# A change to a kernel

A Trainium2 kernel in raw Bass. Each change is traced through the code before it is run; then its result is given, and at the end why.

## The inputs

The reference program's inputs, by name, type and shape:

~~~text
x: float32 [4, 96, 32, 32]
L0_conv_weight: float32 [96, 96, 96]
L0_conv_bias: float32 [96]
L0_conv_mask: float32 [96, 96, 96]
L1_conv_in_proj_w: float32 [384, 96]
L1_conv_conv_w: float32 [192, 1, 3, 3]
L1_conv_conv_b: float32 [192]
L1_conv_x_proj_w: float32 [4, 38, 192]
L1_conv_dt_proj_w: float32 [4, 192, 6]
L1_conv_dt_proj_b: float32 [4, 192]
L1_conv_A_log: float32 [4, 192, 16]
L1_conv_Ds: float32 [4, 192]
L1_conv_ln_g: float32 [192]
L1_conv_ln_b: float32 [192]
L1_conv_c1_w: float32 [384, 192, 1, 1]
L1_conv_c1_b: float32 [384]
L1_conv_bn1_g: float32 [384]
L1_conv_bn1_b: float32 [384]
L1_conv_bn1_m: float32 [384]
L1_conv_bn1_v: float32 [384]
L1_conv_c2_w: float32 [384, 1, 3, 3]
L1_conv_c2_b: float32 [384]
L1_conv_bn2_g: float32 [384]
L1_conv_bn2_b: float32 [384]
L1_conv_bn2_m: float32 [384]
L1_conv_bn2_v: float32 [384]
L1_conv_c3_w: float32 [96, 384, 1, 1]
L1_conv_c3_b: float32 [96]
L1_conv_se1_w: float32 [48, 96]
L1_conv_se1_b: float32 [48]
L1_conv_se2_w: float32 [96, 48]
L1_conv_se2_b: float32 [96]
L2_attn_Wqkv: float32 [96, 288]
L2_attn_bqkv: float32 [288]
L2_attn_Wff: float32 [96, 96]
L2_attn_bff: float32 [96]
L2_ffn_W1: float32 [384, 96]
L2_ffn_b1: float32 [384]
L2_ffn_W2: float32 [96, 384]
L2_ffn_b2: float32 [96]
L3_attn_Wqkv: float32 [96, 288]
L3_attn_bqkv: float32 [288]
L3_attn_Wff: float32 [96, 96]
L3_attn_bff: float32 [96]
L3_ffn_W1: float32 [384, 96]
L3_ffn_b1: float32 [384]
L3_ffn_W2: float32 [96, 384]
L3_ffn_b2: float32 [96]
~~~

## The kernel

This version passes the check below. Parts that the changes do not touch are left out, as marked.

~~~python
from contextlib import ExitStack
import numpy as np
import concourse.bass as bass
from concourse import mybir
ALU = mybir.AluOpType
ACT = mybir.ActivationFunctionType
F32 = mybir.dt.float32
I32 = mybir.dt.int32
BF16 = mybir.dt.bfloat16
F16 = mybir.dt.float16
F8 = mybir.dt.float8e5
AX = mybir.AxisListType.X
NB, C, HW = 4, 96, 32
L = HW * HW
HL = L // 2
PW = HW + 2
E, R, N, K = 192, 6, 16, 4
EB = E - 128
Q = 32
HID = 4 * C
NH, D = 6, C // 6
CH = 128
NCH = L // CH
NT = 6
GN_EPS, LN_EPS, BN_EPS, PHI_EPS = 1e-5, 1e-5, 1e-5, 1e-12
# ... lines 26 to 30 left out
PAIRS = [(OFF01[t], 0, 1, t) for t in range(8)] + [(OFF2[t], 3, 2, 8 + t) for t in range(16)] \
    + [(DIAG[j][t], j, j, 24 + t) for j in range(3) for t in range(5)]
NPAIR = len(PAIRS)
NSEL = 29
# ... lines 35 to 40 left out
    for t, (rows, _, _, _) in enumerate(PAIRS):
# ... lines 42 to 70 left out
CONSTS = [
# ... lines 72 to 75 left out
EVENTS = """setup_w setup_dma pair_dma x_in out_dma setup pair_sym pad_zero
# ... lines 77 to 83 left out
 a2_mean a2_xc a2_sq a2_var a2_rs a2_xn kv2 q2 kvs2 vk2 vkm2 m12 m1s2 att2 ao2
# ... lines 85 to 92 stand in the diff
        def sb(name, shape, dt=F32):
            return ctx.enter_context(nc.sbuf_tensor(name, shape, dt))
        ev = {n: ctx.enter_context(nc.semaphore(n)) for n in EVENTS}
        pa = ctx.enter_context(nc.psum_tensor("pa", [128, L], F32))
        pb = ctx.enter_context(nc.psum_tensor("pb", [128, L], F32))
        pc = ctx.enter_context(nc.psum_tensor("pc", [128, L], F32))
        px = ctx.enter_context(nc.psum_tensor("px", [128, L], F32))
        ps3 = [pa, pb, pc]
# ... lines 101 to 103 left out
        KC = {n: sb(n, [shape[0], shape[1]], BF16 if n == "k_sel" else dt) for n, shape, dt in CONSTS}
# ... lines 105 to 109 left out
        derived = sb("derived", [128, 64])
        tiny = sb("tiny", [128, 64])
# ... lines 112 to 115 left out
        x0 = sb("x0", [C, L])
        pad0 = sb("pad0", [C, PW * PW])
        rep = sb("rep", [128, 4 * L])
        pooled = sb("pooled", [C, L])
        split = sb("split", [C, 3 * L], BF16)
        pp = sb("pp", [128, 2 * HL])
        xa = sb("xa", [C, L])
        xb = sb("xb", [C, L])
        z = sb("z", [128, 2 * L])
        V = sb("V", [128, NT * L])
        Y = sb("Y", [128, NT * L])
        T = sb("T", [128, 2 * L])
        TMP = sb("TMP", [128, 9 * L])
        def wait_alone(engine, sem, value):
            with engine.register() as reg:
# ... lines 131 to 136 stand in the diff
            o = COLS[name] + i
            return cols[base:base + rows, o:o + 1]
# ... lines 139 to 147 left out
        D_TMP = 32
        def dcol(i, rows=128):
            return derived[0:rows, i:i + 1]
        pads1 = TMP[:, 0:2 * PW * PW].rearrange("p (t h w) -> p t h w", t=2, w=PW)
        pads2 = TMP[:, 0:3 * PW * PW].rearrange("p (t h w) -> p t h w", t=3, w=PW)
# ... lines 153 to 155 left out
        x8 = row(V, 2, C).bitcast(F8)[:, 0:L]
        h16 = [row(Y, m).bitcast(F16)[:, 0:L] for m in range(3)]
# ... lines 158 to 163 stand in the diff
            for n in W:
                sp.dma_start(W[n][:, :], w[n][:, :]).then_inc(ev["setup_w"], 16)
            for n, _, _ in CONSTS:
                dst = rep[0:C, 0:NSEL * 128] if n == "k_sel" else KC[n][:, :]
                sp.dma_start(dst, k[n][:, :]).then_inc(ev["setup_w"], 16)
            for i in (2, 3):
                sp.dma_start(bkv[i][:, :], w[f"b_kv{i}"].broadcast_to([128, 4 * C])).then_inc(ev["setup_w"], 16)
                sp.dma_start(xa[:, (i - 2) * HID:(i - 1) * HID], w[f"w_1_{i}"][:, :]).then_inc(ev["setup_w"], 16)
                sp.dma_start(row(z, 0)[:, (i - 2) * 3 * C:(i - 1) * 3 * C], w[f"w_2_{i}"][:, :]).then_inc(ev["setup_w"], 16)
            n = NPAIR * C
# ... lines 174 to 204 stand in the diff
                        pe.wait_ge(ev["rep_sb"], s * 4 + j)
                    for h in range(2):
# ... lines 207 to 212 stand in the diff
                    for t in range(NPAIR + 1):
                        n = h * NPAIR + t
                        if t < NPAIR:
                            _, _, blk, sel = PAIRS[t]
                            if t:
                                pe.wait_ge(ev["pair_pp"], s * 2 * NPAIR + n)
                            mm(px[:, HL:L], KC["k_sel"][:, sel * 128:(sel + 1) * 128],
                               split[:, blk * L + h * HL:blk * L + (h + 1) * HL], start=True, stop=True).then_inc(ev["pair_bc"], 1)
                        if t:
                            pe.wait_ge(ev["pair_pp"], s * 2 * NPAIR + n)
                            if t == 1 and h:
# ... lines 224 to 238 stand in the diff
                    for h in range(2):
                        cs = slice(h * HL, (h + 1) * HL)
                        mm(ps3[t][:, cs], W["w_xp"][:, t * 128:(t + 1) * 128], xiA[:, cs], start=True, stop=False)
# ... lines 242 to 247 stand in the diff
                    if j >= 3:
                        pe.wait_ge(ev["dt_x"], s * NT + j - 2)
                    p = ps3[j % 3]
                    for h in range(2):
                        cs = slice(h * HL, (h + 1) * HL)
                        if j < K:
                            last = mm(p[:, cs], W["w_dt"][Q * j:Q * j + Q, 0:128], T[Q * j:Q * j + Q, cs], start=True, stop=True)
                        else:
                            for b in range(2):
                                d = 2 * (j - K) + b
# ... lines 258 to 263 stand in the diff
                vt = [TMP[:, i * 896:(i + 1) * 896] for i in range(2)]
                gt = [TMP[:, 1792 + i * 512:1792 + (i + 1) * 512] for i in range(2)]
                hs = [TMP[:, 2816 + i * E:2816 + (i + 1) * E] for i in range(2)]
                def turn(c):
                    cs = slice(c * CH, (c + 1) * CH)
# ... lines 269 to 320 left out
            def layer1_out(s):
                pe.wait_ge(ev["comb"], s + 1)
# ... lines 323 to 328 stand in the diff
                    cs = slice(h * HL, (h + 1) * HL)
# ... lines 330 to 341 stand in the diff
                        cs = slice(h * HL, (h + 1) * HL)
                        mm(ps3[m][:, cs], W["w_c1"][:, m * 128:(m + 1) * 128], row(V, 0)[:, cs], start=True, stop=False)
# ... lines 344 to 362 stand in the diff
                    last = mm(pc[0:C, h * HL:(h + 1) * HL], wq[:, 0:C], xn[:, h * HL:(h + 1) * HL], start=True, stop=True)
                last.then_inc(ev[f"q{i}"], 1)
                for c in range(NCH):
# ... lines 366 to 401 stand in the diff
                    flat_scan(s)
                    pe.sem_inc(ev["s_bc"], NT * N)
                with pe.Else():
# ... lines 405 to 453 stand in the diff
                act.wait_ge(ev["xi_done"], s * 2 + 2)
                lo, hi = TMP[0:64, 4 * L:5 * L], TMP[64:128, 4 * L:5 * L]
                fn(V[0:64, 4 * L:5 * L], lo, ACT.Copy).then_inc(ev["xs_act"], 1)
                fn(V[64:128, 4 * L:5 * L], hi[:, ::-1], ACT.Copy).then_inc(ev["xs_act"], 1)
                fn(flip_img(V[0:64, 5 * L:6 * L]), img(lo), ACT.Copy).then_inc(ev["xs_act"], 1)
                fn(flip_img(V[64:128, 5 * L:6 * L])[:, ::-1, ::-1], img(hi), ACT.Copy).then_inc(ev["xs_act"], 1)
# ... lines 460 to 465 stand in the diff
                        act.wait_ge(ev["dt_t2"], s * NT + j - 1)
                    u = row(TMP, 2 + j % 2)
                    fn(u, ps3[j % 3][:, :], ACT.Abs, bias=col("dt_b", j)).then_inc(ev["dt_abs"], 1)
                    fn(row(TMP, j % 2), ps3[j % 3][:, :], ACT.Identity, bias=col("dt_b", j)).then_inc(ev["dt_x"], 1)
# ... lines 470 to 475 stand in the diff
                def out(c):
                    act.wait_ge(ev["f_y"], s * NCH + c + 1)
                    fn(Y[:, :].rearrange("p (j l) -> p j l", j=NT)[:, :, c * CH:(c + 1) * CH],
                       pc[:, 0:NT * CH].rearrange("p (j l) -> p j l", j=NT), ACT.Copy).then_inc(ev["f_yo"], 1)
# ... lines 480 to 487 left out
            def full_scan(s):
                for j in range(NT):
                    with act.Fori(0, N) as n:
                        at = s * NT * N + j * N + n
                        act.wait_ge(ev["s_sel"], at + 1)
                        fn(row(TMP, 1), row(Y, j), ACT.Exp, scale=tiny[:, 12:13])
# ... lines 494 to 541 stand in the diff
                    flat_scan(s)
                    act.sem_inc(ev["s_act"], NT * N)
                with act.Else():
# ... lines 545 to 580 stand in the diff
                own(v.tensor_scalar(sq, sq, 0.5, 1.5, mul, add), s)
                own(v.tensor_tensor(sq, sq, row(Y, 4, C), mul), s, out.dtype == F8)
                if out.dtype == F8:
                    v.tensor_tensor(out, row(V, 0, C), sq, mul, saturate=False).then_inc(ev[g + "_xn"], 1)
# ... lines 585 to 608 stand in the diff
                        n = h * NPAIR + t
                        dve.wait_ge(ev["pair_bc"], s * 2 * NPAIR + n + 1)
                        if n >= 2:
                            dve.wait_ge(ev["pair_mm"], s * 2 * NPAIR + n - 1)
# ... lines 613 to 624 stand in the diff
                        ins = v.tensor_scalar(img(acc), src, col(*w(t)), None, mul)
                    else:
# ... lines 627 to 638 stand in the diff
                                           row(TMP, 6 + i), add, mul).then_inc(ev["xi_done"], 1)
# ... lines 640 to 645 stand in the diff
                    if j >= 2:
                        dve.wait_ge(ev["dt_y"], s * NT + j - 1)
                    own(v.tensor_scalar(t, u, 1.0, -1.0, add, add), s)
                    own(v.tensor_tensor(t, u, t, sub), s)
                    v.scalar_tensor_tensor(t, x, 0.0, t, ALU.max, add).then_inc(ev["dt_t2"], 1)
# ... lines 651 to 656 stand in the diff
                dve.wait_ge(ev["dec_tr"], s + 1)
                own(v.reduce_max(flag_f[0:1, 0:1], pa[0:1, 0:128], AX), s)
                own(v.tensor_scalar(flag_f[0:1, 1:2], flag_f[0:1, 0:1], FLAT, None, ALU.is_lt), s)
                v.tensor_copy(flag_i[0:1, 0:1], flag_f[0:1, 1:2]).then_inc(ev["flag"], 1)
# ... lines 661 to 713 left out
            def layer1_out(s):
# ... lines 715 to 717 left out
                t1, t2, ysA, tB, ysB = (row(V, i) for i in range(5))
                own(v.tensor_tensor(t1, y[0], y[1][:, ::-1], add), s)
                own(v.tensor_tensor(img(t2), flip_img(y[2]), flip_img(y[3])[:, ::-1, ::-1], add), s)
# ... lines 721 to 746 stand in the diff
                own(v.tensor_scalar(tiny[0:C, 11:12], tiny[0:C, 11:12], 1.0, None, add), s)
                dve.wait_ge(ev["xb_free"], s + 1)
# ... lines 749 to 778 stand in the diff
            for i, n in enumerate(("bn1_v", "bn2_v")):
# ... lines 780 to 814 left out
            for i, m in ((0, wsym), (1, Y)):
                m3 = m[:, 0:n].rearrange("p (t o) -> p t o", o=C)
                use = KC["k_use"][:, i * NPAIR:(i + 1) * NPAIR].rearrange("p (t a) -> p t a", a=1).broadcast_to([128, NPAIR, C])
# ... lines 818 to 827 stand in the diff
# ... lines 828 to 832 left out
                with dve.Else():
# ... lines 834 to 844 stand in the diff
            pool.wait_ge(ev["setup"], 1)
            with pool.Fori(0, NB) as s:
                g.memset(TMP[:, 0:2 * PW * PW], 0.0).then_inc(ev["pad_zero"], 1)
# ... lines 848 to 873 left out
class Chain:
    def __init__(self, engine, sem, per, wait_alone):
        self.engine, self.sem, self.per, self.wait_alone, self.k, self.base = engine, sem, per, wait_alone, 0, 0
    def k0(self, ins):
        ins.then_inc(self.sem, 1)
        self.base += 1
        self.engine.wait_ge(self.sem, self.base)
    def start(self):
        self.k = 0
    def __call__(self, ins, s, alone=False):
        ins.then_inc(self.sem, 1)
        self.k += 1
        wait = self.wait_alone if alone else type(self.engine).wait_ge
        wait(self.engine, self.sem, s * self.per + (self.base + self.k))
    def end(self):
        assert self.k == self.per, (self.k, self.per)
# ... lines 890 to 894 left out
    dst = out.rearrange("p (w h) -> p h w", h=HW)
# ... lines 896 to 905 left out
    for rows, _, _, m in PAIRS:
        for q, (_, ds) in enumerate(rows):
            for r, d in enumerate(ds):
                sel[d % Q::Q, m, Q * q + r] = 1.0
    rep = np.zeros((C, 4, 128), f)
# ... lines 911 to 975 left out
    c, d, _ = pair_index()
# ... lines 977 to 991 left out
    c1 = np.zeros((256, 2 * E), f)
# ... lines 993 to 1008 left out
~~~

## The check

Each version is built for the chip and then run in the instruction-level simulator with its race detector on. The run must end, and the outputs must be finite and agree with the reference within bounds. A version can fail by a data race, a semaphore race, a deadlock, NaN or inf, wrong values, a read of memory that it has not written, or a refusal by the build. The simulator fills memory that was never written with NaN and refuses most reads of bytes that still belong to an earlier tile.

## Change 1, to the kernel above

~~~diff
--- before.py
+++ after.py
@@ -85,8 +85,9 @@
  b2_mean b2_xc b2_sq b2_var b2_rs b2_xn up2 up16_2 up8_2 dn2 dn16_2 fo2
  a3_mean a3_xc a3_sq a3_var a3_rs a3_xn kv3 q3 kvs3 vk3 vkm3 m13 m1s3 att3 ao3
  b3_mean b3_xc b3_sq b3_var b3_rs b3_xn up3 up16_3 up8_3 dn3 dn16_3 fo3
- dve_own act_own pool_own""".split()
-ACT_OWN, DVE_OWN = 20, 108
+ x_moved dve_a act_a dve_b act_b dve_setup act_setup""".split()
+OWN = {"act_a": 1, "act_b": 19, "dve_a": 17, "dve_b": 91}
+ROUNDS_BEHIND = {"in": 1, "conv": 1, "proj": 2, "dt": 3, "scan": 0, "ln": 2, "c1": 1, "c2": 0.5, "se": 1, "att": 1.2, "ffn": 1.2}
 SETUP = 16 * (len([n for n, _, _ in WEIGHTS if not n.startswith("pair")]) + len(CONSTS))
 def hybrid_kernel(nc, x_dram, out_dram, w, k):
     with ExitStack() as ctx:
@@ -131,6 +132,23 @@
                 engine.reg_mov(reg, value)
                 engine.wait_ge(ev["setup"], 1)
                 engine.wait_ge(sem, reg)
+        laid = {}
+        def side_by_side(layers, layer0):
+            due = done = 0
+            names = []
+            for part in layers:
+                names.append(part)
+                due += ROUNDS_BEHIND[part]
+                while layer0 and done < int(due):
+                    if next(layer0, "end") == "end":
+                        break
+                    done += 1
+            rounds = done + sum(1 for _ in layer0 or ())
+            laid.setdefault(layer0 is None, (names, rounds))
+            assert laid[layer0 is None] == (names, rounds)
+        def run(part):
+            for _ in part:
+                pass
         def row(buf, i, rows=128):
             return buf[0:rows, i * L:(i + 1) * L]
         def col(name, i=0, rows=128, base=0):
@@ -158,6 +176,8 @@
         hb = [row(V, 3 + m).bitcast(F16)[:, 0:L] for m in range(3)]
         h8 = [row(Y, 3 + m).bitcast(F8)[:, 0:L] for m in range(3)]
         y16, yb16 = row(V, 0, C).bitcast(F16)[:, 0:L], row(Y, 0, C).bitcast(F16)[:, 0:L]
+        g_psum = {"g0": px, "g1": pb}
+        g_tiny = {"g0": tiny[0:C, 16:23], "g1": tiny[0:C, 0:7]}
         block = ctx.enter_context(nc.Block())
         @block.sync
         def _(sp):
@@ -174,31 +194,47 @@
             for dst, name in ((wsym[:, :], "pair_w"), (V[:, 0:n], "pair_m"), (Y[:, 0:n], "pair_wt"), (TMP[:, 0:n], "pair_mt")):
                 sp.dma_start(dst, w[name][:, :]).then_inc(ev["pair_dma"], 16)
             sp.sem_inc(ev["xb_free"], 1)
-            with sp.Fori(0, NB) as s:
+            def load(s):
                 sp.dma_start(x0[:, :], x_dram[bass.ds(s, 1), :, :].rearrange("a c l -> (a c) l")).then_inc(ev["x_in"], 16)
+            def store(s):
                 sp.wait_ge(ev["fo3"], s + 1)
                 sp.dma_start(out_dram[bass.ds(s, 1), :, :].rearrange("a c l -> (a c) l"), xb[:, :]).then_inc(ev["out_dma"], 16)
                 wait_alone(sp, ev["out_dma"], s * 16 + 16)
                 sp.sem_inc(ev["xb_free"], 1)
+            load(0)
+            with sp.Fori(0, NB - 1) as s:
+                wait_alone(sp, ev["x_moved"], s + 1)
+                wait_alone(sp, ev["g1_sum"], s + 1)
+                load(s + 1)
+                store(s)
+            store(NB - 1)
         @block.tensor
         def _(pe):
             mm = nc.tensor.matmul
             def group_norm(g, s):
                 pe.wait_ge(ev[g + "_sum"], s + 1)
-                mm(px[0:C, 0:1], KC["k_grp"][:, :], tiny[0:C, 0:1], start=True, stop=True).then_inc(ev[g + "_mean"], 1)
+                p, t = g_psum[g], g_tiny[g]
+                mm(p[0:C, 0:1], KC["k_grp"][:, :], t[:, 0:1], start=True, stop=True).then_inc(ev[g + "_mean"], 1)
+                yield "in"
                 pe.wait_ge(ev[g + "_sq"], s + 1)
-                mm(px[0:C, 1:2], KC["k_grp"][:, :], tiny[0:C, 2:3], start=True, stop=True).then_inc(ev[g + "_var"], 1)
-            def layer_norm(g, s, x, sq, ready):
+                mm(p[0:C, 1:2], KC["k_grp"][:, :], t[:, 2:3], start=True, stop=True).then_inc(ev[g + "_var"], 1)
+                yield "in"
+            def layer_norm(g, s, x, sq, ready, part):
                 pe.wait_ge(ev[ready], s + 1)
                 for h in range(2):
                     last = mm(pa[0:C, h * HL:(h + 1) * HL], KC["k_one"][0:C, 0:C], x[:, h * HL:(h + 1) * HL], start=True, stop=True)
                 last.then_inc(ev[g + "_mean"], 1)
+                yield part
                 pe.wait_ge(ev[g + "_sq"], s + 1)
                 for h in range(2):
                     last = mm(pb[0:C, h * HL:(h + 1) * HL], KC["k_one"][0:C, 0:C], sq[:, h * HL:(h + 1) * HL], start=True, stop=True)
                 last.then_inc(ev[g + "_var"], 1)
+                yield part
+                yield part
             def layer0(s):
-                group_norm("g0", s)
+                yield from group_norm("g0", s)
+                for _ in range(6):
+                    yield
                 pe.wait_ge(ev["pooled"], s + 1)
                 for j in range(4):
                     if j:
@@ -207,6 +243,8 @@
                         last = mm(px[:, h * HL:(h + 1) * HL], KC["k_rep"][:, j * 128:(j + 1) * 128],
                                   pooled[:, h * HL:(h + 1) * HL], start=True, stop=True)
                     last.then_inc(ev["rep_mm"], 1)
+                    yield
+                    yield
                 pe.wait_ge(ev["rep_sb"], s * 4 + 4)
                 pe.wait_ge(ev["rep_split"], s * 3 + 3)
                 for h in range(2):
@@ -224,15 +262,22 @@
                                 pe.wait_ge(ev["l0_out"], s * 2 + 1)
                             mm(px[0:C, 0:HL], wsym[:, (t - 1) * C:t * C], pp[:, ((n - 1) % 2) * HL:((n - 1) % 2 + 1) * HL],
                                start=(t == 1), stop=(t == NPAIR)).then_inc(ev["pair_mm"], 1)
+                        yield
             def layer1_in(s):
-                group_norm("g1", s)
+                yield from group_norm("g1", s)
+                yield "in"
                 pe.wait_ge(ev["g1_xn"], s + 1)
                 xn = row(TMP, 8, C)
-                for i, (dst, m) in enumerate(((pa, 128), (pb, 128), (pc, 128), (px, 64))):
+                for i, (dst, m) in enumerate(((pa, 128), (pb, 128), (pc, 128), (pa, 64))):
+                    if i == 3:
+                        pe.wait_ge(ev["xi_pad"], s * 2 + 1)
                     for h in range(2):
                         last = mm(dst[0:m, h * HL:(h + 1) * HL], W["w_in"][:, i * 128:i * 128 + m], xn[:, h * HL:(h + 1) * HL],
                                   start=True, stop=True)
                     last.then_inc(ev["inproj"], 1)
+                yield "in"
+                for _ in range(18):
+                    yield "conv"
                 pe.wait_ge(ev["xi_done"], s * 2 + 2)
                 xiA, xiB = row(V, 0), row(TMP, 4, EB)
                 for t in range(2):
@@ -242,6 +287,7 @@
                         last = mm(ps3[t][:, cs], W["w_xp"][0:EB, 256 + t * 128:256 + (t + 1) * 128], xiB[:, cs],
                                   start=False, stop=True)
                     last.then_inc(ev["proj"], 1)
+                yield "proj"
                 pe.wait_ge(ev["proj_act"], s * 4 + 4)
                 pe.wait_ge(ev["proj_dve"], s * 4 + 4)
                 for j in range(NT):
@@ -258,6 +304,7 @@
                                 last = mm(p[64 * b:64 * b + 64, cs], W["w_dt"][Q * d:Q * d + Q, 128:E],
                                           T[Q * d:Q * d + Q, cs], start=True, stop=True)
                     last.then_inc(ev["dt_mm"], 1)
+                    yield "dt"
                 pe.wait_ge(ev["dec_max"], s + 1)
                 pe.transpose(pa[0:1, 0:128], tiny[:, 8:9], KC["k_id"][:, :]).then_inc(ev["dec_tr"], 1)
             def flat_scan(s):
@@ -323,6 +370,7 @@
                 for h in range(2):
                     last = mm(pa[0:64, h * HL:(h + 1) * HL], KC["k_fold"][:, :], row(V, 3)[:, h * HL:(h + 1) * HL], start=True, stop=True)
                 last.then_inc(ev["fold"], 1)
+                yield "ln"
                 pe.wait_ge(ev["ys"], s + 1)
                 ones = KC["k_one"]
                 for h in range(2):
@@ -330,12 +378,15 @@
                     mm(pb[:, cs], ones[:, :], row(V, 2)[:, cs], start=True, stop=False)
                     last = mm(pb[:, cs], ones[0:EB, :], row(V, 4, EB)[:, cs], start=False, stop=True)
                 last.then_inc(ev["lm_mean"], 1)
+                yield "ln"
                 pe.wait_ge(ev["lm_sq"], s + 1)
                 for h in range(2):
                     cs = slice(h * HL, (h + 1) * HL)
                     mm(pc[:, cs], ones[:, :], row(Y, 2)[:, cs], start=True, stop=False)
                     last = mm(pc[:, cs], ones[0:EB, :], row(Y, 3, EB)[:, cs], start=False, stop=True)
                 last.then_inc(ev["lm_var"], 1)
+                for _ in range(8):
+                    yield "ln"
                 pe.wait_ge(ev["lm_u"], s + 1)
                 for m in range(3):
                     for h in range(2):
@@ -344,19 +395,25 @@
                         last = mm(ps3[m][:, cs], W["w_c1"][0:EB, 384 + m * 128:384 + (m + 1) * 128], row(V, 1, EB)[:, cs],
                                   start=False, stop=True)
                     last.then_inc(ev["c1_mm"], 1)
+                    yield "c1"
                 for m in range(3):
+                    for _ in range(9):
+                        yield "c2"
                     pe.wait_ge(ev["c2_act"], s * 3 + m + 1)
                     for h in range(2):
                         last = mm(pa[0:C, h * HL:(h + 1) * HL], W["w_c3"][:, m * C:(m + 1) * C],
                                   row(Y, m)[:, h * HL:(h + 1) * HL], start=(m == 0), stop=(m == 2), skip_group_check=True)
                 last.then_inc(ev["c3_mm"], 1)
+                yield "se"
                 pe.wait_ge(ev["t3"], s + 1)
                 mm(pb[0:48, 0:1], W["w_se1"][:, :], tiny[0:C, 9:10], start=True, stop=True).then_inc(ev["se1"], 1)
+                yield "se"
                 pe.wait_ge(ev["se1_r"], s + 1)
                 mm(pb[0:C, HL:HL + 1], W["w_se2"][:, :], tiny[0:48, 10:11], start=True, stop=True).then_inc(ev["se2"], 1)
+                yield "se"
             def attention(i, s, x, ready):
                 g = f"a{i}"
-                layer_norm(g, s, x, row(V, 1, C), ready)
+                yield from layer_norm(g, s, x, row(V, 1, C), ready, "att")
                 pe.wait_ge(ev[g + "_xn"], s + 1)
                 xn, wq, kv = row(V, 2, C), W[f"w_qkv{i}"], Y[:, 0:NCH * 2 * C].rearrange("p (c n) -> p c n", c=NCH)
                 for h in range(2):
@@ -366,36 +423,43 @@
                     p, o = (pa, pb)[c // 4], ((c % 4) // 2) * HL + (c % 2) * 2 * C
                     last = mm(p[:, o:o + 2 * C], xn[:, c * CH:(c + 1) * CH], wq[:, C:3 * C], start=True, stop=True)
                 last.then_inc(ev[f"kv{i}"], 1)
+                yield "att"
                 pe.wait_ge(ev[f"kvs{i}"], s + 1)
                 for c in range(NCH):
                     last = mm(pa[0:C, 0:C], kv[:, c, C:2 * C], kv[:, c, 0:C], start=(c == 0), stop=(c == NCH - 1))
                 last.then_inc(ev[f"vk{i}"], 1)
+                yield "att"
                 pe.wait_ge(ev[f"vkm{i}"], s + 1)
                 mm(pb[0:C, 0:C], vk_sb, W[f"w_ff{i}"][:, :], start=True, stop=True).then_inc(ev[f"m1{i}"], 1)
+                yield "att"
                 pe.wait_ge(ev[f"m1s{i}"], s + 1)
                 for h in range(2):
                     last = mm(pc[0:C, h * HL:(h + 1) * HL], m1_sb, row(V, 3, C)[:, h * HL:(h + 1) * HL], start=True, stop=True)
                 last.then_inc(ev[f"att{i}"], 1)
+                yield "att"
             def feed_forward(i, s, x, ready):
                 g = f"b{i}"
-                layer_norm(g, s, x, row(V, 1, C), ready)
+                yield from layer_norm(g, s, x, row(V, 1, C), ready, "ffn")
                 wait_alone(pe, ev[g + "_xn"], s + 1)
                 for m in range(3):
                     for h in range(2):
                         last = mm(ps3[m][:, h * HL:(h + 1) * HL], w1q[i][:, m * 128:(m + 1) * 128], x8[:, h * HL:(h + 1) * HL],
                                   start=True, stop=True)
                     last.then_inc(ev[f"up{i}"], 1)
+                yield "ffn"
                 for m in range(3):
                     wait_alone(pe, ev[f"up8_{i}"], s * 3 + m + 1)
                     for h in range(2):
                         last = mm(pa[0:C, h * HL:(h + 1) * HL], w2q[i][:, m * C:(m + 1) * C], h8[m][:, h * HL:(h + 1) * HL],
                                   start=(m == 0), stop=(m == 2), skip_group_check=True)
+                    if m < 2:
+                        yield "ffn"
                 last.then_inc(ev[f"dn{i}"], 1)
+                yield "ffn"
             pe.wait_ge(ev["setup_w"], SETUP)
             pe.wait_ge(ev["setup"], 1)
-            with pe.Fori(0, NB) as s:
-                layer0(s)
-                layer1_in(s)
+            def layers(s):
+                yield from layer1_in(s)
                 wait_alone(pe, ev["flag"], s + 1)
                 flat = pe.value_load(flag_i[0:1, 0:1], min_val=0, max_val=1)
                 with pe.If(flat):
@@ -405,49 +469,76 @@
                     full_scan(s)
                     for n in ("f_tr", "f_g", "f_h", "f_y"):
                         pe.sem_inc(ev[n], NCH)
-                layer1_out(s)
-                attention(2, s, xb[:, :], "l1_out")
-                feed_forward(2, s, xa[:, :], "ao2")
-                attention(3, s, xb[:, :], "fo2")
-                feed_forward(3, s, xa[:, :], "ao3")
+                yield "scan"
+                yield from layer1_out(s)
+                yield from attention(2, s, xb[:, :], "l1_out")
+                yield from feed_forward(2, s, xa[:, :], "ao2")
+                yield from attention(3, s, xb[:, :], "fo2")
+                yield from feed_forward(3, s, xa[:, :], "ao3")
+            run(layer0(0))
+            with pe.Fori(0, NB - 1) as s:
+                side_by_side(layers(s), layer0(s + 1))
+            side_by_side(layers(NB - 1), None)
         @block.scalar
         def _(act):
             fn = nc.scalar.activation
-            own = Chain(act, ev["act_own"], ACT_OWN, wait_alone)
-            def group_norm(g, s, x, junk):
+            own_a = Chain(act, ev["act_a"], OWN["act_a"], wait_alone)
+            own = Chain(act, ev["act_b"], OWN["act_b"], wait_alone)
+            own_setup = Chain(act, ev["act_setup"], 0, wait_alone)
+            def group_norm(g, s, x, junk, own):
+                t = g_tiny[g]
+                yield "in"
                 act.wait_ge(ev[g + "_nm"], s + 1)
-                fn(junk, x, ACT.Square, bias=tiny[0:C, 1:2], accum_out=tiny[0:C, 2:3]).then_inc(ev[g + "_sq"], 1)
+                fn(junk, x, ACT.Square, bias=t[:, 1:2], accum_out=t[:, 2:3]).then_inc(ev[g + "_sq"], 1)
+                if g == "g1":
+                    fn(xa[:, :], x, ACT.Copy).then_inc(ev["x_moved"], 1)
+                yield "in"
                 act.wait_ge(ev[g + "_ve"], s + 1)
-                own(fn(tiny[0:C, 4:5], tiny[0:C, 3:4], ACT.Ln), s)
-                fn(tiny[0:C, 4:5], tiny[0:C, 4:5], ACT.Exp, scale=-0.5).then_inc(ev[g + "_rs"], 1)
+                own(fn(t[:, 4:5], t[:, 3:4], ACT.Ln), s)
+                fn(t[:, 4:5], t[:, 4:5], ACT.Exp, scale=-0.5).then_inc(ev[g + "_rs"], 1)
+                yield "in"
             def inverse_root(g, s, rows, var, scale):
                 act.wait_ge(ev[g + "_var"], s + 1)
                 own(fn(row(Y, 4, rows), var, ACT.Ln, scale=scale, bias=dcol(D_EPS, rows)), s)
                 own(fn(row(Y, 4, rows), row(Y, 4, rows), ACT.Exp, scale=-0.5), s)
                 fn(row(Y, 5, rows), row(Y, 4, rows), ACT.Square).then_inc(ev[g + "_rs"], 1)
-            def layer_norm(g, s):
+            def layer_norm(g, s, part):
+                yield part
                 act.wait_ge(ev[g + "_xc"], s + 1)
                 fn(row(V, 1, C), row(V, 0, C), ACT.Square).then_inc(ev[g + "_sq"], 1)
+                yield part
                 inverse_root(g, s, C, pb[0:C, :], -1.0)
+                yield part
             def layer0(s):
+                own_a.start()
                 act.wait_ge(ev["x_in"], s * 16 + 16)
-                group_norm("g0", s, x0[:, :], pooled[:, :])
+                yield from group_norm("g0", s, x0[:, :], pooled[:, :], own_a)
+                for _ in range(5):
+                    yield
                 for j in range(4):
                     act.wait_ge(ev["rep_mm"], s * 4 + j + 1)
                     fn(row(rep, j), px[:, :], ACT.Copy).then_inc(ev["rep_sb"], 1)
                     if j < 3:
                         act.wait_ge(ev["rep_sb"], s * 4 + j + 1)
                         fn(split[:, j * L:(j + 1) * L], rep[0:C, j * L:(j + 1) * L], ACT.Copy).then_inc(ev["rep_hi"], 1)
+                    yield
+                    yield
+                for _ in range(2 * (NPAIR + 1)):
+                    yield
+                own_a.end()
             def layer1_in(s):
-                group_norm("g1", s, xa[:, :], row(TMP, 7, C))
+                yield from group_norm("g1", s, x0[:, :], row(TMP, 7, C), own)
                 act.wait_ge(ev["pad_zero"], s * 2 + 1)
                 for i, p in enumerate((pa, pb)):
                     act.wait_ge(ev["inproj"], s * 4 + i + 1)
                     fn(pads1[:, i, 1:1 + HW, 1:1 + HW], img(p[:, :]), ACT.Copy).then_inc(ev["xi_pad"], 1)
                 act.wait_ge(ev["inproj"], s * 4 + 4)
                 fn(row(z, 0), pc[:, :], ACT.Copy).then_inc(ev["z_sb"], 1)
-                fn(row(z, 1, EB), px[0:EB, :], ACT.Copy).then_inc(ev["z_sb"], 1)
+                fn(row(z, 1, EB), pa[0:EB, :], ACT.Copy).then_inc(ev["z_sb"], 1)
+                yield "in"
                 for i in range(2):
+                    for _ in range(9):
+                        yield "conv"
                     act.wait_ge(ev["conv"], s * 2 + i + 1)
                     fn(row(TMP, 6 + i), row(TMP, 3 + 2 * i), ACT.Sigmoid, bias=col("conv_b", i)).then_inc(ev["xi_sig"], 1)
                 nc.scalar.preload_act_table_set(LOG_EXP)
@@ -460,6 +551,7 @@
                 for d in range(K):
                     act.wait_ge(ev["proj"], s * 2 + 1)
                     to_order(fn_copy, T[Q * d:Q * d + Q, 0:L], pa[Q * d:Q * d + Q, :], d).then_inc(ev["proj_act"], 1)
+                yield "proj"
                 for j in range(NT):
                     act.wait_ge(ev["dt_mm"], s * NT + j + 1)
                     if j >= 2:
@@ -470,6 +562,7 @@
                     act.wait_ge(ev["dt_abs"], s * NT + j + 1)
                     own(fn(u, u, ACT.Exp, scale=-1.0), s)
                     fn(row(Y, j), u, ACT.Ln, bias=one_col).then_inc(ev["dt_u"], 1)
+                    yield "dt"
             def fn_copy(out, in_):
                 return fn(out, in_, ACT.Copy)
             def flat_scan(s):
@@ -494,48 +587,67 @@
                         fn(row(TMP, 2), row(TMP, 0), ACT.Sigmoid, scale=tiny[:, 12:13], bias=dcol(D_SIG)).then_inc(ev["s_act"], 1)
                 nc.scalar.preload_act_table_set(LOG_EXP)
             def layer1_out(s):
+                yield "ln"
+                yield "ln"
                 act.wait_ge(ev["lm_xc"], s + 1)
                 fn(row(Y, 2), row(Y, 0), ACT.Square)
                 fn(row(Y, 3, EB), row(Y, 1, EB), ACT.Square).then_inc(ev["lm_sq"], 1)
+                yield "ln"
                 inverse_root("lm", s, 128, pc[:, :], -C / E)
+                for _ in range(7):
+                    yield "ln"
                 act.wait_ge(ev["pad_zero"], s * 2 + 2)
                 for m in range(3):
                     act.wait_ge(ev["c1_mm"], s * 3 + m + 1)
                     fn(pads2[:, m, 1:1 + HW, 1:1 + HW], img(ps3[m][:, :]), ACT.Relu, scale=dcol(D_S1 + m), bias=dcol(D_B1 + m)) \
                         .then_inc(ev["c1_act"], 1)
+                    yield "c1"
                 for m in range(3):
+                    for _ in range(9):
+                        yield "c2"
                     act.wait_ge(ev["c2_dve"], s * 3 + m + 1)
                     fn(row(Y, m), row(TMP, 4 + m), ACT.Relu, scale=dcol(D_S2 + m), bias=dcol(D_B2 + m)).then_inc(ev["c2_act"], 1)
                 act.wait_ge(ev["c3_mm"], s + 1)
                 fn(row(V, 2, C), pa[0:C, :], ACT.Identity, bias=col("c3_b", 0, C), accum_out=tiny[0:C, 9:10]).then_inc(ev["t3"], 1)
+                yield "se"
                 act.wait_ge(ev["se1"], s + 1)
                 fn(tiny[0:48, 10:11], pb[0:48, 0:1], ACT.Relu, scale=1.0 / L, bias=col("se1_b", 0, 48)).then_inc(ev["se1_r"], 1)
+                yield "se"
                 act.wait_ge(ev["se2"], s + 1)
                 fn(tiny[0:C, 11:12], pb[0:C, HL:HL + 1], ACT.Exp, scale=-1.0, bias=dcol(D_NSE2, C)).then_inc(ev["se2_e"], 1)
+                yield "se"
             def attention(i, s):
-                layer_norm(f"a{i}", s)
+                yield from layer_norm(f"a{i}", s, "att")
                 act.wait_ge(ev[f"q{i}"], s + 1)
                 own(fn(row(V, 3, C), pc[0:C, :], ACT.Identity, bias=col(f"bq{i}", 0, C)), s)
+                yield "att"
+                yield "att"
                 act.wait_ge(ev[f"m1{i}"], s + 1)
                 fn(m1_sb, pb[0:C, 0:C], ACT.Copy).then_inc(ev[f"m1s{i}"], 1)
+                yield "att"
+                yield "att"
             def feed_forward(i, s):
-                layer_norm(f"b{i}", s)
-                for m in range(3):
+                yield from layer_norm(f"b{i}", s, "ffn")
+                act.wait_ge(ev[f"up{i}"], s * 3 + 1)
+                fn(h16[0], ps3[0][:, :], ACT.Copy).then_inc(ev[f"up16_{i}"], 1)
+                yield "ffn"
+                for m in (1, 2):
                     act.wait_ge(ev[f"up{i}"], s * 3 + m + 1)
                     fn(h16[m], ps3[m][:, :], ACT.Copy).then_inc(ev[f"up16_{i}"], 1)
+                    yield "ffn"
                 act.wait_ge(ev[f"dn{i}"], s + 1)
                 fn(y16, pa[0:C, :], ACT.Copy).then_inc(ev[f"dn16_{i}"], 1)
+                yield "ffn"
             one_col = dcol(D_ONE)
             act.wait_ge(ev["setup_dma"], 1)
             nc.scalar.preload_act_table_set(LOG_EXP)
             fn(dcol(D_LN1), one_col, ACT.Ln)
-            own.k0(fn(derived[:, D_TMP + 6:D_TMP + 12], derived[:, D_TMP:D_TMP + 6], ACT.Ln))
+            own_setup.k0(fn(derived[:, D_TMP + 6:D_TMP + 12], derived[:, D_TMP:D_TMP + 6], ACT.Ln))
             fn(derived[:, D_TMP + 6:D_TMP + 12], derived[:, D_TMP + 6:D_TMP + 12], ACT.Exp, scale=-0.5).then_inc(ev["setup_act"], 1)
             act.wait_ge(ev["setup"], 1)
-            with act.Fori(0, NB) as s:
+            def layers(s):
                 own.start()
-                layer0(s)
-                layer1_in(s)
+                yield from layer1_in(s)
                 wait_alone(act, ev["flag"], s + 1)
                 flat = act.value_load(flag_i[0:1, 0:1], min_val=0, max_val=1)
                 with act.If(flat):
@@ -545,36 +657,53 @@
                     full_scan(s)
                     for n in ("f_vt", "f_yo"):
                         act.sem_inc(ev[n], NCH)
-                layer1_out(s)
+                yield "scan"
+                yield from layer1_out(s)
                 for i in (2, 3):
-                    attention(i, s)
-                    feed_forward(i, s)
+                    yield from attention(i, s)
+                    yield from feed_forward(i, s)
                 own.end()
+            run(layer0(0))
+            with act.Fori(0, NB - 1) as s:
+                side_by_side(layers(s), layer0(s + 1))
+            side_by_side(layers(NB - 1), None)
         @block.vector
         def _(dve):
             v = nc.vector
-            own = Chain(dve, ev["dve_own"], DVE_OWN, wait_alone)
+            own_a = Chain(dve, ev["dve_a"], OWN["dve_a"], wait_alone)
+            own = Chain(dve, ev["dve_b"], OWN["dve_b"], wait_alone)
+            own_setup = Chain(dve, ev["dve_setup"], 0, wait_alone)
             mul, add, sub = ALU.mult, ALU.add, ALU.subtract
-            def newton(g, s, out, first, square, value):
+            def newton(own, s, out, first, square, value):
                 own(v.tensor_tensor(square, square, value, mul), s)
                 own(v.tensor_scalar(square, square, -0.5, 1.5, mul, add), s)
                 own(v.tensor_tensor(out, first, square, mul), s)
-            def group_norm(g, s, x, out, scale):
-                v.reduce_sum(tiny[0:C, 0:1], x, AX).then_inc(ev[g + "_sum"], 1)
+            def group_norm(g, s, x, out, scale, own):
+                p, t = g_psum[g], g_tiny[g]
+                v.reduce_sum(t[:, 0:1], x, AX).then_inc(ev[g + "_sum"], 1)
                 dve.wait_ge(ev[g + "_mean"], s + 1)
-                v.tensor_copy(tiny[0:C, 1:2], px[0:C, 0:1]).then_inc(ev[g + "_nm"], 1)
+                v.tensor_copy(t[:, 1:2], p[0:C, 0:1]).then_inc(ev[g + "_nm"], 1)
+                yield "in"
                 dve.wait_ge(ev[g + "_var"], s + 1)
-                v.tensor_scalar(tiny[0:C, 3:4], px[0:C, 1:2], -1.0, GN_EPS, mul, add).then_inc(ev[g + "_ve"], 1)
+                v.tensor_scalar(t[:, 3:4], p[0:C, 1:2], -1.0, GN_EPS, mul, add).then_inc(ev[g + "_ve"], 1)
+                yield "in"
+                yield "in"
                 dve.wait_ge(ev[g + "_rs"], s + 1)
-                own(v.tensor_tensor(tiny[0:C, 5:6], tiny[0:C, 4:5], tiny[0:C, 4:5], mul), s)
-                newton(g, s, tiny[0:C, 6:7], tiny[0:C, 4:5], tiny[0:C, 5:6], tiny[0:C, 3:4])
+                own(v.tensor_tensor(t[:, 5:6], t[:, 4:5], t[:, 4:5], mul), s)
+                newton(own, s, t[:, 6:7], t[:, 4:5], t[:, 5:6], t[:, 3:4])
                 if scale != 1.0:
-                    own(v.tensor_scalar(tiny[0:C, 6:7], tiny[0:C, 6:7], scale, None, mul), s)
-                v.tensor_scalar(out, x, tiny[0:C, 1:2], tiny[0:C, 6:7], add, mul).then_inc(ev[g + "_xn"], 1)
+                    own(v.tensor_scalar(t[:, 6:7], t[:, 6:7], scale, None, mul), s)
+                if g == "g1":
+                    dve.wait_ge(ev["x_moved"], s + 1)
+                    x = xa[:, :]
+                v.tensor_scalar(out, x, t[:, 1:2], t[:, 6:7], add, mul).then_inc(ev[g + "_xn"], 1)
                 dve.wait_ge(ev[g + "_xn"], s + 1)
-            def layer_norm(g, s, x, out):
+            def layer_norm(g, s, x, out, part):
                 dve.wait_ge(ev[g + "_mean"], s + 1)
                 v.tensor_tensor(row(V, 0, C), x, pa[0:C, :], add).then_inc(ev[g + "_xc"], 1)
+                yield part
+                yield part
+                yield part
                 dve.wait_ge(ev[g + "_rs"], s + 1)
                 sq = row(Y, 5, C)
                 own(v.scalar_tensor_tensor(sq, pb[0:C, :], LN_EPS, sq, sub, mul), s)
@@ -585,24 +714,34 @@
                 else:
                     v.tensor_tensor(out, row(V, 0, C), sq, mul).then_inc(ev[g + "_xn"], 1)
             def layer0(s):
+                own_a.start()
                 dve.wait_ge(ev["x_in"], s * 16 + 16)
                 p3 = pad0[:, :].rearrange("p (h w) -> p h w", w=PW)
-                group_norm("g0", s, x0[:, :], p3[:, 1:1 + HW, 1:1 + HW], 1.0 / 9.0)
+                yield from group_norm("g0", s, x0[:, :], p3[:, 1:1 + HW, 1:1 + HW], 1.0 / 9.0, own_a)
+                yield
                 n = PW * HW
                 h1 = rep[0:C, 0:n].rearrange("p (h w) -> p h w", w=HW)
                 h2 = rep[0:C, 2 * L:2 * L + n].rearrange("p (h w) -> p h w", w=HW)
-                own(v.tensor_tensor(h1, p3[:, :, 0:HW], p3[:, :, 1:1 + HW], add), s)
-                own(v.tensor_tensor(h2, h1, p3[:, :, 2:2 + HW], add), s)
-                own(v.tensor_tensor(h1[:, 0:HW, :], h2[:, 0:HW, :], h2[:, 1:1 + HW, :], add), s)
+                own_a(v.tensor_tensor(h1, p3[:, :, 0:HW], p3[:, :, 1:1 + HW], add), s)
+                yield
+                own_a(v.tensor_tensor(h2, h1, p3[:, :, 2:2 + HW], add), s)
+                yield
+                own_a(v.tensor_tensor(h1[:, 0:HW, :], h2[:, 0:HW, :], h2[:, 1:1 + HW, :], add), s)
+                yield
                 v.tensor_tensor(img(pooled[:, :]), h1[:, 0:HW, :], h2[:, 2:2 + HW, :], add).then_inc(ev["pooled"], 1)
+                yield
                 for j in range(3):
                     dve.wait_ge(ev["rep_hi"], s * 3 + j + 1)
                     r, sp = pp[0:C, 0:L], split[:, j * L:(j + 1) * L]
-                    own(v.tensor_tensor(r, row(rep, j, C), sp, sub), s)
-                    own(v.tensor_copy(sp[Q:2 * Q, :], r[Q:2 * Q, :]), s)
-                    own(v.tensor_copy(sp[2 * Q:C, :], r[2 * Q:C, :]), s)
+                    own_a(v.tensor_tensor(r, row(rep, j, C), sp, sub), s)
+                    own_a(v.tensor_copy(sp[Q:2 * Q, :], r[Q:2 * Q, :]), s)
+                    yield
+                    own_a(v.tensor_copy(sp[2 * Q:C, :], r[2 * Q:C, :]), s)
                     v.tensor_tensor(sp[2 * Q:C, :], r[2 * Q:C, :], sp[2 * Q:C, :], sub).then_inc(ev["rep_split"], 1)
                     dve.wait_ge(ev["rep_split"], s * 3 + j + 1)
+                    yield
+                yield
+                yield
                 dve.wait_ge(ev["rep_sb"], s * 4 + 4)
                 for h in range(2):
                     for t in range(NPAIR):
@@ -613,12 +752,15 @@
                         a = PAIRS[t][1]
                         v.tensor_tensor(pp[:, (n % 2) * HL:(n % 2 + 1) * HL], rep[:, a * L + h * HL:a * L + (h + 1) * HL],
                                         px[:, HL:L], mul).then_inc(ev["pair_pp"], 1)
+                        yield
                     dve.wait_ge(ev["pair_mm"], s * 2 * NPAIR + (h + 1) * NPAIR)
                     cs = slice(h * HL, (h + 1) * HL)
-                    v.scalar_tensor_tensor(xa[:, cs], px[0:C, 0:HL], col("bias0", 0, C), x0[:, cs], add, add) \
+                    v.scalar_tensor_tensor(x0[:, cs], px[0:C, 0:HL], col("bias0", 0, C), x0[:, cs], add, add) \
                         .then_inc(ev["l0_out"], 1)
+                    yield
                 dve.wait_ge(ev["l0_out"], s * 2 + 2)
-            def depthwise(s, acc, pad, w, done):
+                own_a.end()
+            def depthwise(s, acc, pad, w, done, part):
                 for t in range(9):
                     src = pad[:, t // 3:t // 3 + HW, t % 3:t % 3 + HW]
                     if t == 0:
@@ -627,12 +769,16 @@
                         ins = v.scalar_tensor_tensor(img(acc), src, col(*w(t)), img(acc), mul, add)
                     if t < 8:
                         own(ins, s)
+                        yield part
                 ins.then_inc(ev[done], 1)
+                yield part
             def layer1_in(s):
-                group_norm("g1", s, xa[:, :], row(TMP, 8, C), 1.0)
+                dve.wait_ge(ev["l0_out"], s * 2 + 2)
+                yield from group_norm("g1", s, x0[:, :], row(TMP, 8, C), 1.0, own)
+                yield "in"
                 for i in range(2):
                     dve.wait_ge(ev["xi_pad"], s * 2 + i + 1)
-                    depthwise(s, row(TMP, 3 + 2 * i), pads1[:, i], lambda t, i=i: ("conv_w", 9 * i + t), "conv")
+                    yield from depthwise(s, row(TMP, 3 + 2 * i), pads1[:, i], lambda t, i=i: ("conv_w", 9 * i + t), "conv", "conv")
                 for i in range(2):
                     dve.wait_ge(ev["xi_sig"], s * 2 + i + 1)
                     v.scalar_tensor_tensor(row(V, 0) if i == 0 else row(TMP, 4), row(TMP, 3 + 2 * i), col("conv_b", i),
@@ -640,6 +786,7 @@
                 dve.wait_ge(ev["proj"], s * 2 + 2)
                 for d in range(K):
                     to_order(v.tensor_copy, T[Q * d:Q * d + Q, L:2 * L], pb[Q * d:Q * d + Q, :], d).then_inc(ev["proj_dve"], 1)
+                yield "proj"
                 for j in range(NT):
                     x, u, t = row(TMP, j % 2), row(TMP, 2 + j % 2), row(TMP, 5 + j % 2)
                     dve.wait_ge(ev["dt_u"], s * NT + j + 1)
@@ -651,6 +798,7 @@
                     dve.wait_ge(ev["dt_t2"], s * NT + j + 1)
                     v.scalar_tensor_tensor(row(Y, j), row(Y, j), dcol(D_LN1), t, sub, add, accum_out=ssum[:, j:j + 1]) \
                         .then_inc(ev["dt_y"], 1)
+                    yield "dt"
                 dve.wait_ge(ev["dt_y"], s * NT + NT)
                 own(v.tensor_tensor(ssum[:, 0:NT], ssum[:, 0:NT], derived[:, D_AMAX:D_AMAX + NT], mul), s)
                 v.reduce_max(tiny[:, 8:9], ssum[:, 0:NT], AX).then_inc(ev["dec_max"], 1)
@@ -721,26 +869,40 @@
                 v.tensor_tensor(img(tB[0:64, :]), img(y[4][0:64, :]), flip_img(y[5][0:64, :]), add)
                 v.tensor_tensor(img(tB[64:128, :]), img(y[4][64:128, :])[:, ::-1, ::-1], flip_img(y[5][64:128, :])[:, ::-1, ::-1], add) \
                     .then_inc(ev["comb"], 1)
+                yield "ln"
                 v.scalar_tensor_tensor(ysA, t1, dcol(D_DSA), t2, add, add)
                 dve.wait_ge(ev["fold"], s + 1)
                 v.tensor_scalar(ysB[0:EB, :], pa[0:EB, :], dcol(D_DSB, EB), None, add).then_inc(ev["ys"], 1)
                 dve.wait_ge(ev["ys"], s + 1)
+                yield "ln"
                 xcA, xcB = row(Y, 0), row(Y, 1, EB)
                 dve.wait_ge(ev["lm_mean"], s + 1)
                 own(v.scalar_tensor_tensor(xcA, pb[:, :], C / E, ysA, mul, add), s)
                 v.scalar_tensor_tensor(xcB, pb[0:EB, :], C / E, ysB[0:EB, :], mul, add).then_inc(ev["lm_xc"], 1)
+                yield "ln"
+                yield "ln"
+                yield "ln"
                 dve.wait_ge(ev["lm_rs"], s + 1)
                 rs, sq = row(Y, 4), row(Y, 5)
                 own(v.tensor_scalar(t1, pc[:, :], -C / E, LN_EPS, mul, add), s)
-                newton("lm", s, sq, rs, sq, t1)
+                yield "ln"
+                newton(own, s, sq, rs, sq, t1)
+                yield "ln"
                 own(v.scalar_tensor_tensor(xcA, xcA, col("ln_g", 0), sq, mul, mul), s)
+                yield "ln"
                 own(v.scalar_tensor_tensor(xcB, xcB, col("ln_g", 1, EB), sq[0:EB, :], mul, mul), s)
+                yield "ln"
                 dve.wait_ge(ev["z_sb"], s * 2 + 2)
                 v.scalar_tensor_tensor(row(V, 0), xcA, col("ln_b", 0), row(z, 0), add, mul)
                 v.scalar_tensor_tensor(row(V, 1, EB), xcB, col("ln_b", 1, EB), row(z, 1, EB), add, mul).then_inc(ev["lm_u"], 1)
+                yield "ln"
+                for m in range(3):
+                    yield "c1"
                 for m in range(3):
                     dve.wait_ge(ev["c1_act"], s * 3 + m + 1)
-                    depthwise(s, row(TMP, 4 + m), pads2[:, m], lambda t, m=m: ("c2_w", 9 * m + t), "c2_dve")
+                    yield from depthwise(s, row(TMP, 4 + m), pads2[:, m], lambda t, m=m: ("c2_w", 9 * m + t), "c2_dve", "c2")
+                for _ in range(3):
+                    yield "se"
                 dve.wait_ge(ev["se2_e"], s + 1)
                 own(v.tensor_scalar(tiny[0:C, 11:12], tiny[0:C, 11:12], 1.0, None, add), s)
                 own(v.reciprocal(tiny[0:C, 11:12], tiny[0:C, 11:12]), s)
@@ -749,30 +911,36 @@
                 v.scalar_tensor_tensor(xb[:, :], row(V, 2, C), tiny[0:C, 11:12], xa[:, :], mul, add).then_inc(ev["l1_out"], 1)
                 dve.wait_ge(ev["l1_out"], s + 1)
             def attention(i, s):
-                layer_norm(f"a{i}", s, xb[:, :], row(V, 2, C))
+                yield from layer_norm(f"a{i}", s, xb[:, :], row(V, 2, C), "att")
+                yield "att"
                 dve.wait_ge(ev[f"kv{i}"], s + 1)
                 bias = bkv[i][:, :].rearrange("p (a n) -> p a n", a=1).broadcast_to([128, 2, 4 * C])
                 for h, p in enumerate((pa, pb)):
                     last = v.tensor_tensor(Y[:, h * 8 * C:(h + 1) * 8 * C].rearrange("p (b n) -> p b n", b=2),
                                            p[:, :].rearrange("p (b n) -> p b n", b=2)[:, :, 0:4 * C], bias, add)
                 last.then_inc(ev[f"kvs{i}"], 1)
+                yield "att"
                 dve.wait_ge(ev[f"vk{i}"], s + 1)
                 v.tensor_tensor(vk_sb, pa[0:C, 0:C], KC["k_head"][:, :], mul).then_inc(ev[f"vkm{i}"], 1)
+                yield "att"
                 dve.wait_ge(ev[f"att{i}"], s + 1)
                 v.scalar_tensor_tensor(xa[:, :], pc[0:C, :], col(f"bff{i}", 0, C), xb[:, :], add, add).then_inc(ev[f"ao{i}"], 1)
                 dve.wait_ge(ev[f"ao{i}"], s + 1)
+                yield "att"
             def feed_forward(i, s):
-                layer_norm(f"b{i}", s, xa[:, :], x8)
+                yield from layer_norm(f"b{i}", s, xa[:, :], x8, "ffn")
                 for m in range(3):
                     dve.wait_ge(ev[f"up16_{i}"], s * 3 + m + 1)
                     own(v.tensor_scalar(hb[m], h16[m], dcol(D_B1Q + 3 * (i - 2) + m), 0.0, add, ALU.max), s, True)
                     v.tensor_copy(h8[m], hb[m], saturate=False).then_inc(ev[f"up8_{i}"], 1)
+                    yield "ffn"
                 dve.wait_ge(ev[f"dn16_{i}"], s + 1)
                 own(v.tensor_scalar(yb16, y16, dcol(D_B2Q + i - 2, C), None, add), s)
                 v.tensor_tensor(xb[:, :], xa[:, :], yb16, add).then_inc(ev[f"fo{i}"], 1)
                 dve.wait_ge(ev[f"fo{i}"], s + 1)
+                yield "ffn"
             dve.wait_ge(ev["setup_w"], SETUP)
-            o = own.k0
+            o = own_setup.k0
             o(v.memset(dcol(D_EPS), LN_EPS))
             o(v.memset(dcol(D_SIG), -float(np.log(PHI_EPS))))
             o(v.memset(dcol(D_ONE), 1.0))
@@ -818,10 +986,9 @@
                 o(v.tensor_tensor(m3, m3, use, mul))
             v.tensor_tensor(wsym[:, :], wsym[:, :], Y[:, 0:n], add).then_inc(ev["setup"], 1)
             dve.wait_ge(ev["setup"], 1)
-            with dve.Fori(0, NB) as s:
+            def layers(s):
                 own.start()
-                layer0(s)
-                layer1_in(s)
+                yield from layer1_in(s)
                 wait_alone(dve, ev["flag"], s + 1)
                 flat = dve.value_load(flag_i[0:1, 0:1], min_val=0, max_val=1)
                 with dve.If(flat):
@@ -834,11 +1001,16 @@
                     full_scan(s)
                     for n in ("f_gm", "f_hs"):
                         dve.sem_inc(ev[n], NCH)
-                layer1_out(s)
+                yield "scan"
+                yield from layer1_out(s)
                 for i in (2, 3):
-                    attention(i, s)
-                    feed_forward(i, s)
+                    yield from attention(i, s)
+                    yield from feed_forward(i, s)
                 own.end()
+            run(layer0(0))
+            with dve.Fori(0, NB - 1) as s:
+                side_by_side(layers(s), layer0(s + 1))
+            side_by_side(layers(NB - 1), None)
         @block.gpsimd
         def _(pool):
             g = nc.gpsimd
~~~

### Trace

1. The diff, in order.
- EVENTS: the three `*_own` names become `x_moved` and six chain names. `OWN` and `ROUNDS_BEHIND` are added.
- `side_by_side` and `run` drive generators and assert a common layout across engines.
- `g_psum`, `g_tiny`: g0 on `px` and tiny 16:23, g1 on `pb` and tiny 0:7.
- SP: `load(0)`, then per trip waits on `x_moved` and `g1_sum`, `load(s + 1)`, `store(s)`, and a last store.
- PE: yields. The fourth in-projection moves from `px` to `pa`, behind `xi_pad`.
- ACT: g1 reads `x0` and copies it to `xa` with `x_moved`. The z tail comes from `pa`. Chains are split and yields added.
- DVE: layer0 writes its result into `x0`. g1 reads `x0`, then `xa`. Chains are split and yields added.
- PE, ACT, DVE: `run(layer0(0))`, a loop of NB - 1 = 3 trips with layer0 one image ahead, then the last image alone.

2. Can the `laid` assertion fail at the build? Part names on PE:
- in: 2 + 1 + 1 = 4; conv 18; proj 1; dt 6; scan 1.
- ln: 1 + 1 + 8 = 10; c1 3; c2 27; se 3.
- att: 3 + 4 = 7; ffn: 3 + 1 + 2 + 1 = 7, each twice.
ACT: in 3 + 1, conv 9 + 9, proj 1, dt 6, scan 1, ln 3 + 7, c1 3, c2 27, se 3, att 3 + 4, ffn 3 + 1 + 2 + 1. DVE: in 3 + 1, conv 9 + 9, proj 1, dt 6, scan 1, ln 1 + 1 + 3 + 5 = 10, c1 3, c2 27, se 3, att 3 + 1 + 3, ffn 3 + 3 + 1. The lists agree.

3. Layer0 rounds, with NPAIR = 8 + 16 + 15 = 39:
- PE: 2 + 6 + 8 + 2·40 = 96.
- ACT: 3 + 5 + 8 + 80 = 96.
- DVE: 3 + 1 + 4 + 6 + 2 + 80 = 96.
The trailing `sum(1 for _ in layer0 or ())` exhausts the generator, so `own_a.end()` is reached. The assertion holds.

4. Chain lengths.
- act_a: the g0 Ln, 1.
- act_b: the g1 Ln 1, dt 6, five inverse roots 10, two q copies 2, total 19.
- dve_a: g0 gives 1 + 3 + 1 = 5, pooling 3, the splits 9, total 17.
- dve_b: the old 108 less 17 is 91.
No `OWN` constant disagrees. The build has four more semaphores than before; the full name list is left out, so that total cannot be formed.

5. Prologue, image 0. SP issues `load(0)`, and `x_in` reaches 16. ACT waits `x_in` ≥ 0·16 + 16 = 16, DVE the same, and both pass. DVE forms `g0_sum`, PE writes `px[0:C, 0:1]`, DVE copies it out and increments `g0_nm`, and ACT squares `x0` into `pooled`. The rest of layer0 keeps its old waits. DVE ends by writing `x0[:, cs]` in place from `px` and `x0`, and `l0_out` reaches 2. The prologue completes.

6. Is `x0` safe from `load(1)`? SP waits `x_moved` ≥ 1 and `g1_sum` ≥ 1. The g1 readers of `x0` are the DVE `reduce_sum`, which increments `g1_sum`, and the ACT Square followed by the Copy that increments `x_moved`. The Trainium skill's PSUM page calls the ScalarE queue strict FIFO, and the Copy follows the Square there. The final g1 `tensor_scalar` reads `xa`. No data race appears here, and the load does depend on an ACT instruction from `layers(s)`.

7. Where does ACT place that Copy relative to its wait for the next image? Trip s = 0, `side_by_side(layers(0), layer0(1))`:
- `layers` runs `own.start()` and enters `group_norm("g1", ...)`. Its body is `t = g_tiny[g]` and then `yield "in"`. No instruction has been emitted.
- In `side_by_side`, due = 0 + 1 = 1 and done = 0, so `while layer0 and done < int(due)` calls `next(layer0)`.
- `layer0(1)` runs `own_a.start()` and `act.wait_ge(ev["x_in"], s * 16 + 16)` with s = 1, a wait for 32. It then enters g0's `group_norm` and yields at once. done = 1.
- Only now does `layers` resume with `act.wait_ge(ev["g1_nm"], 1)`, the Square, and `fn(xa[:, :], x, ACT.Copy).then_inc(ev["x_moved"], 1)`.
The ACT stream is therefore: wait `x_in` ≥ 32, then wait `g1_nm` ≥ 1, Square, Copy.

8. Can `x_in` reach 32 without that Copy? `load` is its only incrementer: 16 from `load(0)`, and the next 16 from `load(1)`. In the SP loop, `wait_alone(sp, ev["x_moved"], s + 1)` stands before `load(s + 1)`, so at s = 0 it needs `x_moved` ≥ 1. `x_moved` is a name new in this diff, so no unchanged left-out line increments it, and its single `then_inc` is the ACT Copy. ACT waits for SP's load, and SP waits for ACT's Copy. The cycle is closed.

9. Could ACT pass its wait in another way? The architecture page gives each engine its own instruction stream, and nothing on ACT lets the later Copy overtake a blocked semaphore wait. The wait value does not depend on data. `int(due)` for the first part is exactly 1 with `"in": 1`, so layer0 is not held back a round.

10. The other engines at that time. DVE emits g1's `reduce_sum`, waits `g1_mean`, copies from `pb`, increments `g1_nm`, then yields, and layer0(1) waits `x_in` ≥ 32. On DVE the order puts its part of the handover first, but it still blocks on the same load. PE emits g1's mean into `pb`, yields, then waits `g0_sum` ≥ 2, which DVE gives only after `x_in` reaches 32. Pool cannot release any of them: it touches neither `x_in` nor `x_moved` in the printed lines.

11. Could a race be reported before the stall? The accesses of trip 0 that run are the DVE `reduce_sum` of `x0` after `l0_out` ≥ 2, the PE write to `pb[0:C, 0:1]` after `g1_sum`, the DVE read after `g1_mean`, and Pool's memset of the pads in `TMP`. Pool waits for `setup`, and `TMP` is not touched by layer0. g0 and g1 use separate tiny columns and separate PSUM tensors. No unordered pair appears.

12. Remaining places, briefly. The fourth in-projection overwrites `pa` only after `xi_pad` ≥ s*2 + 1, ACT's read of `pa`, so it closes. ACT's read of `pa` into z precedes the next `pa` write by PE, which waits for `xi_done`; DVE reaches that only through the sigmoids that ACT issues after the z copies. Overwriting `xa` follows `g1_nm`, which DVE issues after its `fo3` wait. Whether left-out scan lines use tiny 16:23 is not shown; no scan is reached.

13. Weighing. The layout, rounds and chain counts let the kernel build, and the printed accesses up to the first loop trip are ordered. The ACT/SP cycle of steps 7 and 8 is certain on every schedule at s = 0: ACT at `x_in` ≥ 32, SP at `x_moved` ≥ 1. The forecast is a deadlock, met before any output is stored.

Verdict before the run: it deadlocks (chance of passing: 2 in 100).

### Result

The version deadlocked.

~~~text
DeadlockException: Deadlock detected!
simulate(): machine quiescent with 42 timeline(s) still parked — deadlock:
  core 0 I-2378: parked on SemWait { wait: SyncWait { sync_type: semaphore, id: 103, ant_name: Some("x_in"), wait_mode: sem_ge_reg, wait_value: None, wait_reg: Some("Activation_tmp_2375") }, receive_overhead_ns: 4 }
  core 0 I-3528: parked on SemWait { wait: SyncWait { sync_type: semaphore, id: 103, ant_name: Some("x_in"), wait_mode: sem_ge_reg, wait_value: None, wait_reg: Some("DVE_tmp_3525") }, receive_overhead_ns: 7 }
  core 0 I-474: parked on SemWait { wait: SyncWait { sync_type: semaphore, id: 108, ant_name: Some("g0_sum"), wait_mode: sem_ge_reg, wait_value: None, wait_reg: Some("PE_tmp_471") }, receive_overhead_ns: 29 }
[cut]
~~~

## Trying a fix

Steps 7 and 8 found this fault: `I-2378`, register `Activation_tmp_2375`, is ACT's early `x_in` wait, ahead of the Copy that SP's load needs. `I-3528` on DVE and `g0_sum` `I-474` on PE only follow. The wait must come after that Copy, beside the Square that first reads `x0`.

~~~diff
--- before.py
+++ after.py
@@ -489,4 +489,6 @@
                 t = g_tiny[g]
                 yield "in"
+                if g == "g0":
+                    act.wait_ge(ev["x_in"], s * 16 + 16)
                 act.wait_ge(ev[g + "_nm"], s + 1)
                 fn(junk, x, ACT.Square, bias=t[:, 1:2], accum_out=t[:, 2:3]).then_inc(ev[g + "_sq"], 1)
@@ -512,5 +514,4 @@
             def layer0(s):
                 own_a.start()
-                act.wait_ge(ev["x_in"], s * 16 + 16)
                 yield from group_norm("g0", s, x0[:, :], pooled[:, :], own_a)
                 for _ in range(5):
~~~

ACT now passes the first layer0 round without a wait, runs g1's Square and Copy after `g1_nm`, and only then waits for `x_in`. DVE has already given `g1_sum` and `g1_nm`, so SP can load. Names, rounds and chain counts stay as they are. The printed waits of the later rounds look for work of the same or an earlier round. The main risk is a left-out scan line that shares `px`, `tiny` or a layer0 buffer. Chance of passing: 76 in 100.

The patched version passed the check.

The pass confirms that moving ACT's wait cures the cycle; the patched version was not run on a chip. No round or overlap of the change is given up. "Must" and "first reads `x0`" fit ACT's stream alone: DVE's `reduce_sum` reads `x0` earlier, behind its own `x_in` wait. It leads through `g0_sum`, `g0_mean` and `g0_nm` to the Square, so ACT's wait adds no order there. The forecast's risk about left-out lines did not appear.

## Why change 1 failed

The deciding rule comes from the code: a wait must not precede, in its own stream, the increment that its producer needs. Before the change SP's load did not wait for `x_moved`, and ACT took each image through layer0 before `layer1_in`, so an `x_in` wait had no such increment behind it. The Trainium skill's hang page lists unsatisfiable semaphore waits as a cause of hangs, so a chip would hang too (not run).

The trace in hindsight. The forecast was right. Steps 7 and 8 decided it, and they hold. The message confirms the ACT wait on `x_in` of step 7, and the DVE wait on `x_in` and the PE wait on `g0_sum` of step 10. Its printed part does not show SP's wait on `x_moved`; that half of the cycle rests on the code and on the patch that passed. Recounting gives the same 96 layer0 rounds per engine and chain lengths 1, 19, 17 and 91. Step 3 is wrong on one detail: the parts' values in `ROUNDS_BEHIND` add up to about 115, so the 97th `next` call, inside the `while` loop, already exhausts the generator and reaches `own_a.end()`, and the trailing `sum` adds 0. The count of 96 stands. The build succeeded, which settles step 4's open semaphore total. Step 8 also took it that no left-out line increments `x_in`, an old name; the message bears this out as far as the run got, since ACT and DVE stayed parked on it. Step 12 left open whether left-out scan lines use tiny 16:23. The failing run reached no scan; the patched version ran to its end and passed, so the check found no fault there on the paths it took.

To carry over. When a change interleaves the next iteration's work into each engine's stream, expand the first trip per engine and check that no wait is emitted ahead of an increment that its producer needs, directly or through another engine. A wait for the next load is one case.
